# A change to a kernel

A Trainium2 kernel in raw Bass. Each change is traced through the code before it is run; then its result is given, and at the end why.

## The inputs

From the reference program:

~~~python
kernel_name = 'mk_conv_preact_d2_conv_nchw64_r2_425499'
~~~

The reference program's inputs, by name, type and shape:

~~~text
x: float32 [16, 32, 128, 128]
L0_conv_att_w1: float32 [17, 32]
L0_conv_bn_gamma: float32 [17]
L0_conv_bn_beta: float32 [17]
L0_conv_att_w2: float32 [4, 17]
L0_conv_weight: float32 [4, 32, 1, 3, 3]
L0_conv_conv1_w: float32 [32, 32]
L0_conv_conv1_b: float32 [32]
L1_conv_w_hidden: float32 [192, 32]
L1_conv_w_dw: float32 [192, 1, 3, 3]
L1_conv_norm_w: float32 [64]
L1_conv_norm_b: float32 [64]
L1_conv_w_out: float32 [32, 64]
~~~

## The kernel

This version passes the check below. Parts that the changes do not touch are left out, as marked.

~~~python
from contextlib import ExitStack
from itertools import islice
import numpy as np
import concourse.bass as bass
from concourse import mybir
EPS = 1e-5
TEMPERATURE = 30.0
X_SCALE = 256.0
TINY = 1e-30
TABLES = {"tables": (("identity", 128), ("inverse", 192), ("w_out", 64), ("cross_sign", 1)),
          "weights": (("quarter_mean", 128), ("eye", 32), ("w1", 128), ("w2", 4), ("dyn_w", 36), ("conv1", 32),
                      ("conv1_b", 1), ("gamma", 1), ("beta", 1), ("hidden_qk", 32), ("dw_qk", 9), ("hidden_v", 32),
                      ("dw_v", 9), ("norm_w", 1), ("norm_b", 1))}
def constants():
    p = np.arange(128)
    same_channel = (p[:, None] % 32 == p[None, :] % 32).astype(np.float32)
    out = {"identity": np.eye(128, dtype=np.float32), "quarter_mean": same_channel / 4}
    out["eye"] = np.tile(np.eye(32, dtype=np.float32), (4, 1))
    u, v = np.divmod(np.arange(64), 8)
    mirror = 8 * (-u % 8) + -v % 8
    real = np.flatnonzero(mirror == np.arange(64))
    pairs = np.flatnonzero(mirror > np.arange(64))
# ... lines 23 to 28 left out
        dy, dx = tap // 3, tap % 3
# ... lines 30 to 32 left out
    row, tap = np.divmod(np.arange(72), 9)
# ... lines 34 to 38 left out
    out["inverse"] = np.tile(inverse, (4, 1)).astype(np.float32)
    out["cross_sign"] = np.tile(cross_sign, (4, 1)).astype(np.float32)
    return out
def build(nc, t, out):
    f32, f16 = mybir.dt.float32, mybir.dt.float16
    ALU, ACT, X_AXIS = mybir.AluOpType, mybir.ActivationFunctionType, mybir.AxisListType.X
    x = t["x"]
    NB, C, H, W = x.shape
    PIX = H * W
    Q = 4
    QPIX = PIX // Q
    NCH = QPIX // 512
    WP = W + 2
    HALF = H // 2 + 2
    BAND = H // Q + 2
    WIN = 100
    LAST = 2 * NB - 1
    SUMS = 6
    def dram(name, shape, dt):
        return nc.dram_tensor(name, shape, dt, kind="Internal").ap()
    x2_d = dram("x2_d", [NB, C, PIX], f32)
    xn_d = dram("xn_d", [NB, 2, C, H + 2, WP], f16)
    ctx = ExitStack()
    with ctx:
        def sb(name, cols, dt=f32, rows=128):
            return ctx.enter_context(nc.sbuf_tensor(name, [rows, cols], dt))[:, :]
        banks = [ctx.enter_context(nc.psum_tensor(f"bank{i}", [128, 512], f32))[:, :] for i in range(8)]
        def semaphore(name):
            return ctx.enter_context(nc.semaphore(name))
        def positive(value):
            return not isinstance(value, int) or value > 0
        s_small_in = semaphore("small_in")
        s_x_in = [semaphore(f"x_in{s}") for s in range(3)]
        s_x2_out = [semaphore(f"x2_out{s}") for s in range(3)]
        s_pads_stored = semaphore("pads_stored")
        s_xn_out = semaphore("xn_out")
        s_transforms_in = semaphore("transforms_in")
        s_xs_in = [semaphore(f"xs_in{s}") for s in range(3)]
        s_res_in = semaphore("res_in")
        s_out_stored = semaphore("out_stored")
        s_x_edges = semaphore("x_edges")
        s_pads_zero = semaphore("pads_zero")
        s_pool_consts = semaphore("pool_consts")
        s_win_room = semaphore("win_room")
        s_prep = semaphore("prep")
        s_prep_qk = semaphore("prep_qk")
        s_prep_v = semaphore("prep_v")
        s_qk_t = semaphore("qk_t")
        s_v_t = semaphore("v_t")
        s_hidden_hi = semaphore("hidden_hi")
        s_v_hi = semaphore("v_hi")
        s_low_qk = semaphore("low_qk")
        s_low_parts = semaphore("low_parts")
        s_taps_mm = semaphore("taps_mm")
        s_taps = semaphore("taps")
        s_g_mm = semaphore("g_mm")
        s_g_ready = semaphore("g_ready")
        s_st = {k: semaphore(f"st{k}") for k in (1, 2)}
        s_mv = semaphore("mv")
        s_mean_mm = semaphore("mean_mm")
        s_dev = semaphore("dev")
        s_dev_sq = semaphore("dev_sq")
        s_varq = semaphore("varq")
        s_var_mm = semaphore("var_mm")
        s_ve = semaphore("ve")
        s_rstd = semaphore("rstd")
        s_neg_mean = semaphore("neg_mean")
        s_centred = semaphore("centred")
        s_halo_zero = semaphore("halo_zero")
        s_shift1 = semaphore("shift1")
        s_quarter_xn = semaphore("quarter_xn")
        s_pooled_mm = semaphore("pooled_mm")
        s_pooled = semaphore("pooled")
        s_hid_mm = semaphore("hid_mm")
        s_hid = semaphore("hid")
        s_hid_relu = semaphore("hid_relu")
        s_logit_mm = semaphore("logit_mm")
        s_neg_max = semaphore("neg_max")
        s_neg_max_t = semaphore("neg_max_t")
        s_gate_exp = semaphore("gate_exp")
        s_gate_den = semaphore("gate_den")
        s_gate = semaphore("gate")
        s_chan_scale = semaphore("chan_scale")
        s_exps = semaphore("exps")
        s_exp_inv = semaphore("exp_inv")
        s_att = semaphore("att")
        s_att_mm = semaphore("att_mm")
        s_att_all = semaphore("att_all")
        s_agg = semaphore("agg")
        s_taps_w = semaphore("taps_w")
        s_conv_w = semaphore("conv_w")
        s_conv_mm = semaphore("conv_mm")
        s_x2_ready = semaphore("x2_ready")
        s_scale2 = semaphore("scale2")
        s_shift2 = semaphore("shift2")
        s_xh_ready = semaphore("xh_ready")
        s_x2n_ready = semaphore("x2n_ready")
        s_xl_ready = semaphore("xl_ready")
        s_win_ready = semaphore("win_ready")
        s_hidden_mm = semaphore("hidden_mm")
        s_h_ready = semaphore("h_ready")
        s_q_mm = semaphore("q_mm")
        s_q_copied = semaphore("q_copied")
        s_k_mm = semaphore("k_mm")
        s_prod_ready = semaphore("prod_ready")
        s_spectrum = semaphore("spectrum")
        s_inverse_mm = semaphore("inverse_mm")
        s_y_ready = semaphore("y_ready")
        s_pixel_stats = semaphore("pixel_stats")
        s_y_centred = semaphore("y_centred")
        s_var_eps = semaphore("var_eps")
        s_root = semaphore("root")
        s_y_norm = semaphore("y_norm")
        s_turned = semaphore("turned")
        s_t_copied = semaphore("t_copied")
        s_v_mm = semaphore("v_mm")
        s_gated = semaphore("gated")
        s_project_mm = semaphore("project_mm")
        s_res_done = semaphore("res_done")
        def at(ap, offset, *dims):
            return bass.AP(tensor=ap.tensor, offset=ap.offset + offset, ap=[ap.ap[0]] + [list(d) for d in dims])
# ... lines 160 to 167 left out
        WORDS = 53200
        arena = sb("arena", WORDS)
        top = [0]
        def take(cols, dt=f32):
            words = cols if dt == f32 else (cols + 1) // 2
            if words >= 16:
                top[0] = -(-top[0] // 16) * 16
            a = arena[:, top[0]:top[0] + words]
            top[0] += words
            assert top[0] <= WORDS, top[0]
            return a if dt == f32 else a.bitcast(dt)
# ... lines 179 to 187 left out
        hidden_w = take(128, f16)
        v_w = take(9 * 64, f16)
        powers = take(8)
        tiny = {n: take(c) for n, c in (("v_scale", 1), ("v_shift", 1), ("pixel_stats", 96), ("var_eps", 32), ("rstd", 32))}
        phases = top[0]
        xq = [take(BAND * W) for _ in range(3)]
        x2_1, x2_2 = [take(QPIX) for _ in range(2)]
# ... lines 195 to 206 left out
        st1, st2 = take(6 * NCH), take(6 * NCH)
        tiny |= {n: take(c) for n, c in (
            ("mv", 4), ("mean", 2), ("dev", 2), ("dev_sq", 2), ("varq", 2), ("ve", 2), ("rstds", 2), ("neg_mean", 1),
            ("x2_bias0", 1), ("x2_bias1", 1), ("shift1", 1), ("scale2", 1), ("shift2", 1),
            ("quarter_xn", 1), ("pooled", 1), ("hid", 1), ("hid_relu", 1), ("neg_max", 1), ("neg_max_t", 1), ("exps", 4),
            ("exp_sum", 1), ("exp_inv", 1), ("att", 4), ("att_all", 4), ("gate_exp", 1), ("gate_den", 1), ("gate", 1),
            ("chan_scale", 1), ("agg", 9), ("gammas", 1), ("qk_max", 1), ("qk_inv", 1), ("qk_back", 1),
# ... lines 214 to 220 left out
        Y = take(64 * 64)
        gated = [take(512) for _ in range(2)]
        res = take(2048)
        xs_late = take(HALF * WP, f16)
        top[0] = max(top[0], stage1_end)
        xs = [take(HALF * WP, f16) for _ in range(2)] + [xs_late]
        G_q = take(64 * 64)
        G_k = take(64 * 64)
        win = [take(1632, f16) for _ in range(3)]
        block = ctx.enter_context(nc.Block())
        def image(b):
            return b if 0 <= b < NB else None
        def psum_of(t, r):
            return banks[r] if t == 0 else banks[(4, 5, 6, 0)[r]]
        PIECES = ((0, 0), (0, 1), (0, 2), (0, 3), (1, 3), (1, 0), (1, 1), (1, 2))
        def columns(k):
            t, r = PIECES[k]
            return slice(1024 * r + 512 * t, 1024 * r + 512 * t + 512)
        @block.sync
        def _(sp):
# ... lines 241 to 252 left out
            def store_xn(b):
                for part, buf in ((0, xh), (1, xl)):
                    rows = xn_d[b, part, :, 1:H + 1, :].rearrange("ch (r c y) w -> ch r c (y w)", r=4, c=4)
                    for c in range(4):
                        sp.dma_start(rows[:, :, c, :], buf[32 * c:32 * c + 32, :].rearrange("p (r e) -> p r e", r=4)).then_inc(
                            s_xn_out, 16)
            def load_transforms():
                for buf, name in ((spectra, "spectra"), (row_mask, "row_mask"), (tap_rows, "tap_rows")):
                    rows, cols = t[name].shape
                    sp.dma_start(buf[0:rows, 0:cols], t[name]).then_inc(s_transforms_in, 16)
            def load_xs(u, paced=True):
                b, half = divmod(u, 2)
                for g in range(4):
                    src = xn_d[b, g % 2, :, half * (H // 2):half * (H // 2) + HALF, :].rearrange("c h w -> c (h w)")
                    sp.dma_start(xs[u % 3][32 * g:32 * g + 32, :], src).then_inc(s_xs_in[u % 3], 16)
                    if paced:
                        sp.wait_ge(s_xs_in[u % 3], 64 * (u // 3) + 16 * (g + 1))
            for name, pack in packs.items():
                sp.dma_start(pack, t[name]).then_inc(s_small_in, 16)
            sp.wait_ge(s_x_edges, 6)
            load_x(0, range(Q))
            load_transforms()
# ... lines 275 to 278 left out
            for b in range(-1, NB + 2):
# ... lines 280 to 284 left out
                if prev is not None:
                    sp.wait_ge(s_x2_ready, NCH * b)
                    store_x2(prev)
                if later is not None:
                    load_x(later, (2, 3))
                if b == NB + 1:
                    load_xs(1, paced=False)
                if older is not None:
                    sp.wait_ge(s_xl_ready, 4 * (older + 1))
                    store_xn(older)
                if b == NB - 3:
                    sp.wait_ge(s_xn_out, 128 * (older + 1))
                    sp.wait_ge(s_pads_stored, 32)
                    load_xs(0, paced=False)
            def image_rows(base, b, half, jr, s):
                first = (half * 8 + 2 * s + jr) * 8 * W
                return base[b, :, half * (PIX // 2):(half + 1) * (PIX // 2)].rearrange(
                    "c (l r) -> c l r", l=2)[:, :, first - half * (PIX // 2):first - half * (PIX // 2) + 8 * W]
            def load_res(u, pair):
                for s in range(2):
                    p0 = 64 * pair + 32 * s
                    sp.dma_start(res[p0:p0 + 32, :].rearrange("p (l r) -> p l r", l=2),
                                 image_rows(x2_d, u // 2, u % 2, pair, s)).then_inc(s_res_in, 16)
            def store_res(u):
                y = out.rearrange("b c h w -> b c (h w)")
                sp.wait_ge(s_res_done, 4 * (u + 1))
                for part in range(4):
                    pair, s = divmod(part, 2)
                    sp.dma_start(image_rows(y, u // 2, u % 2, pair, s),
                                 res[32 * part:32 * part + 32, :].rearrange("p (l r) -> p l r", l=2)).then_inc(s_out_stored, 16)
                    sp.wait_ge(s_out_stored, 64 * u + 16 * (part + 1))
            sp.wait_ge(s_xn_out, 128 * NB)
            load_res(0, 0)
            load_res(0, 1)
            for u in range(1, LAST + 1):
                if u < LAST:
                    sp.wait_ge(s_hidden_mm, 32 * u + 1)
                    load_xs(u + 1)
                store_res(u - 1)
                sp.wait_ge(s_inverse_mm, 4 * u + 3)
                load_res(u, 0)
                sp.wait_ge(s_res_in, 64 * u + 32)
                load_res(u, 1)
            store_res(LAST)
            sp.wait_ge(s_out_stored, 64 * 2 * NB)
        @block.gpsimd
        def _(pool):
            pool.memset(powers, -0.5).then_inc(s_pool_consts, 1)
            pool.memset(ones_row, 1.0).then_inc(s_pool_consts, 1)
            for s in range(3):
                pool.memset(xq[s][0:32, 0:W], 0.0).then_inc(s_x_edges, 1)
                pool.wait_ge(s_x_edges, 2 * s + 1)
                pool.memset(xq[s][96:128, (BAND - 1) * W:BAND * W], 0.0).then_inc(s_x_edges, 1)
                pool.wait_ge(s_x_edges, 2 * s + 2)
            pool.wait_ge(s_prep_v, 1)
            pool.memset(xh.bitcast(f32), 0.0).then_inc(s_pads_zero, 1)
            pool.memset(xl.bitcast(f32), 0.0).then_inc(s_pads_zero, 1)
            for s in range(3):
                pool.memset(win[s][:, 16 * WIN:1632].bitcast(f32), 0.0).then_inc(s_win_room, 1)
            pool.wait_ge(s_pool_consts, 2)
            pool.wait_ge(s_pads_zero, 2)
            pool.wait_ge(s_win_room, 3)
            for b in range(-1, NB + 1):
                pool.wait_ge(s_ve, b + 2)
                pool.tensor_tensor(tiny["rstds"], tiny["ve"], powers[:, 0:2], ALU.pow).then_inc(s_rstd, 1)
                pool.wait_ge(s_rstd, b + 2)
                if b + 1 < NB:
                    pool.wait_ge(s_centred, 4 * (b + 1) + 1)
                    pool.memset(xq[(b + 1) % 3][0:32, 0:W], 0.0).then_inc(s_halo_zero, 1)
                    pool.wait_ge(s_halo_zero, 2 * (b + 1) + 1)
# ... lines 355 to 361 left out
                    pool.tensor_tensor(tiny["rstd"][:, slot], tiny["var_eps"][:, slot], powers, ALU.pow).then_inc(s_root, 1)
# ... lines 363 to 366 left out
        def _(pe):
# ... lines 368 to 405 left out
            TAPS = ((0, 1), (0, 0), (0, 2), (1, 0), (1, 2), (2, 0), (2, 2), (1, 1), (2, 1))
# ... lines 407 to 463 left out
            def v_chunk(u, k, jr, groups, between):
# ... lines 465 to 469 left out
                for tap in range(9):
                    dy, dx = tap // 3, tap % 3
                    for s in range(2):
                        row = 8 * (2 * s + jr) + dy
                        mm = pe.matmul(v_banks[chunk % 3][64 * s:64 * s + 64, :], v_w[:, 64 * tap:64 * tap + 64],
                                       at(xs[u % 3], row * WP + 32 * k + dx, [32 * WP, 2], [WP, 8], [1, 32]),
                                       start=tap == 0, stop=tap == 8)
                    if (tap + 1) * groups // 9 > tap * groups // 9:
                        between()
                mm.then_inc(s_v_mm, 1)
            def turn(u, k, jr):
                pe.wait_ge(s_y_norm, 8 * u + 2 * k + jr + 1)
# ... lines 482 to 494 left out
            def front(u, tail):
                groups = iter(range(32 if u is not None else 0))
                def hidden(n=1):
                    for g in islice(groups, n):
                        hidden_group(u, g, banks[0:4] if tail is None else ring_banks)
                if tail is None:
                    hidden(8)
                    beside(NB, 5)
                    hidden(8)
                    beside(NB, 7)
                    hidden(16)
                    return
                hidden(3)
                for k in range(4):
                    v_chunk(tail, k, 1, (5, 5, 4, 3)[k], hidden)
                    if k > 0:
                        project(tail, k - 1)
                    turn(tail, k, 0)
                    if k < 3:
                        v_chunk(tail, k + 1, 0, (5, 4, 3)[k], hidden)
                    if k < 3 or u is None:
                        turn(tail, k, 1)
# ... lines 517 to 583 left out
        def _(act):
# ... lines 585 to 588 left out
            act.activation(v_w[:, 0:512], banks[7], ACT.Copy)
            act.activation(v_w[:, 512:576], banks[0][:, 0:64], ACT.Copy).then_inc(s_v_hi, 1)
            stats_psum = banks[7]
            def evacuate(b, k):
                if k == 0 and b > 2:
                    act.wait_ge(s_xl_ready, 4 * (b - 2))
                t, r = PIECES[k]
                act.wait_ge(s_conv_mm, NCH * b + (r + 1 if t == 0 else 8))
                act.activation(x2[b % 3][:, columns(k)], psum_of(t, r), ACT.Identity, bias=tiny[f"x2_bias{b % 2}"]).then_inc(s_x2_ready, 1)
            def centre_x(b, i):
                if b is not None:
                    act.wait_ge(s_neg_mean, b + 1)
                    piece = xq[b % 3][:, (0, 9, 17, 25)[i] * W:(9, 17, 25, 34)[i] * W]
                    act.activation(piece, piece, ACT.Identity, bias=tiny["neg_mean"]).then_inc(s_centred, 1)
            def norm(b, i):
                if b is not None:
                    act.wait_ge(s_shift2, b + 1)
                    act.wait_ge(s_x2_out[b % 3], 64 * (b // 3 + 1))
                    piece = x2[b % 3][:, QPIX // 2 * i:QPIX // 2 * (i + 1)]
                    act.activation(piece, piece, ACT.Identity, bias=tiny["shift2"], scale=tiny["scale2"]).then_inc(s_x2n_ready, 1)
            def high(b, i):
                if b is not None:
                    rows = slice(16 * i, 16 * i + 16)
                    act.wait_ge(s_x2n_ready, 2 * b + 1 + i)
                    if b == 0:
                        act.wait_ge(s_pads_stored, 32)
                    if b > 0:
                        act.wait_ge(s_xn_out, 128 * b)
                    act.activation(xh.rearrange("p (h w) -> p h w", w=WP)[:, rows, 1:W + 1],
                                   x2[b % 3].rearrange("p (h w) -> p h w", w=W)[:, rows, :], ACT.Copy).then_inc(s_xh_ready, 1)
# ... lines 619 to 655 left out
                if here is not None:
                    for k in range(4, NCH):
                        evacuate(here, k)
            high(NB - 2, 0)
            high(NB - 2, 1)
            h_rows = hwin.rearrange("p (c j) -> p c j", j=128)
            Y_out = Y.rearrange("p (s c j) -> p c s j", s=2, j=32)
            def windows_out(u, g, ring):
                pr, k = g // 4, g % 4
                first = 64 * (pr // 4) + 32 * (pr // 2 % 2) + 8 * k + 4 * (pr % 2)
                act.wait_ge(s_hidden_mm, 32 * u + g + 1)
                act.activation(h_rows[0:WIN, :, first:first + 4],
                               ring[g % len(ring)][0:WIN, :].rearrange("p (i c) -> p c i", i=4), ACT.Copy).then_inc(s_h_ready, 1)
            def turned_out(u, k, jr):
                act.wait_ge(s_turned, 8 * u + 2 * k + jr + 1)
                if k > 0:
                    act.wait_ge(s_project_mm, 4 * u + k)
                for lam in range(2):
                    ins = act.activation(at(gated[jr], 256 * lam, [32, 8], [8, 4], [1, 8]),
                                         at(banks[4], 64 * lam, [8, 8], [128, 4], [1, 8]), ACT.Identity,
                                         bias=tiny["v_shift"], scale=tiny["v_scale"])
                ins.then_inc(s_t_copied, 1)
            def front(u, tail):
                groups = iter(range(32 if u is not None else 0))
                def some(n):
                    for g in islice(groups, n):
                        windows_out(u, g, banks[0:4] if tail is None else ring_banks)
                if tail is None:
                    some(16)
                    norm(NB - 1, 0)
                    norm(NB - 1, 1)
                    some(8)
                    high(NB - 1, 0)
                    some(8)
                    high(NB - 1, 1)
                    act.wait_ge(s_xl_ready, 4 * (NB - 1))
                    return
                for p, groups_before in enumerate((8, 5, 5, 4, 4, 3, 3)):
                    some(groups_before)
                    turned_out(tail, p // 2, p % 2)
                if u is None:
                    turned_out(tail, 3, 1)
            def spectral(u, tail):
                for m in range(8):
                    act.wait_ge(s_q_mm, 8 * u + m + 1)
                    if positive(16 * u + 2 * m - 2):
                        act.wait_ge(s_prod_ready, 16 * u + 2 * m - 2)
                    act.activation(q_sb[m % 2], q_bank, ACT.Copy).then_inc(s_q_copied, 1)
                    if m == 0 and tail is not None:
                        turned_out(tail, 3, 1)
                    if m in (3, 5):
                        inverse_out(u, m // 2 - 1)
                inverse_out(u, 2)
                inverse_out(u, 3)
            def inverse_out(u, e):
                if u == 0 and e == 0:
                    act.wait_ge(s_xl_ready, 4 * NB)
                act.wait_ge(s_inverse_mm, 4 * u + e + 1)
                for c in range(4):
                    act.activation(Y_out[:, 16 * e + c:16 * e + 16:4, :, :],
                                   i_banks(e)[c][:, 256 * (e % 2):256 * (e % 2) + 256].rearrange("p (c s j) -> p c s j", s=2, j=32),
                                   ACT.Copy).then_inc(s_y_ready, 1)
            front(0, None)
            spectral(0, None)
            act.wait_ge(s_xn_out, 128 * NB)
            for b in range(NB - 1):
                for half in (1, 0):
                    u = 2 * b + 2 - half
# ... lines 724 to 729 left out
        def _(dve):
            T = tiny
# ... lines 732 to 770 left out
            dve.tensor_scalar(T["v_scale"], small["norm_w"], T["v_back"], None, ALU.mult)
            dve.tensor_scalar(T["v_shift"], small["norm_b"], T["v_back"], None, ALU.mult)
# ... lines 773 to 782 left out
            def first_stats(b, pieces):
                if b is not None:
                    dve.wait_ge(s_x_in[b % 3], 64 * (b // 3 + 1))
                    for k in pieces:
                        dve.bn_stats(st1[:, 6 * k:6 * k + 6], xq[b % 3][:, W + 512 * k:W + 512 * k + 512]).then_inc(s_st[1], 1)
            def second_stats(b, pieces):
                if b is not None:
                    for k in pieces:
                        dve.wait_ge(s_x2_ready, NCH * b + k + 1)
                        dve.bn_stats(st2[:, 6 * k:6 * k + 6], x2[b % 3][:, columns(k)]).then_inc(s_st[2], 1)
            def low(b, i):
                if b is not None:
                    dve.wait_ge(s_xh_ready, 2 * b + 1 + i // 2)
                    rows = slice(8 * i, 8 * i + 8)
                    padded = lambda a: a.rearrange("p (h w) -> p h w", w=WP)[:, rows, 1:W + 1]
                    dve.tensor_tensor(padded(xl), x2[b % 3].rearrange("p (h w) -> p h w", w=W)[:, rows, :], padded(xh),
                                      ALU.subtract).then_inc(s_xl_ready, 1)
            def aggregate(turn, prev, after):
                if prev is not None:
# ... lines 802 to 813 left out
                dve.tensor_copy(T["mean"], stats_bank[:, 0:2])
# ... lines 815 to 819 left out
            def variance_eps(turn):
                dve.wait_ge(s_var_mm, turn)
                dve.tensor_scalar(T["ve"], stats_bank[:, 2:4], EPS, None, ALU.add).then_inc(s_ve, 1)
            def shifts(turn, prev, after):
                dve.wait_ge(s_rstd, turn)
                if prev is not None:
                    dve.tensor_scalar(T["scale2"], T["rstds"][:, 0:1], X_SCALE, None, ALU.mult).then_inc(s_scale2, 1)
                    dve.wait_ge(s_scale2, prev + 1)
                    dve.scalar_tensor_tensor(T["shift2"], T["mean"][:, 0:1], -1.0, T["scale2"], ALU.mult, ALU.mult).then_inc(s_shift2, 1)
                if after is not None:
                    dve.scalar_tensor_tensor(T["shift1"], T["mean"][:, 1:2], -1.0, T["rstds"][:, 1:2], ALU.mult, ALU.mult).then_inc(s_shift1, 1)
                    dve.wait_ge(s_shift1, after + 1)
                    dve.scalar_tensor_tensor(T["quarter_xn"], T["mv"][:, 2:3], T["rstds"][:, 1:2], T["shift1"], ALU.mult,
                                             ALU.add).then_inc(s_quarter_xn, 1)
# ... lines 834 to 909 left out
                first_stats(later, range(1, 3))
                weights(after)
                first_stats(later, range(3, NCH))
            for i in range(4):
                low(NB - 2, i)
            Y4 = Y.rearrange("p (s c j) -> p s c j", s=2, j=32)
            over = lambda a: a.rearrange("p (s j) -> p s j", s=2).unsqueeze(2).broadcast_to([128, 2, 64, 4])
            def window(u, r):
                if positive(32 * u + 4 * (r - 2)):
                    dve.wait_ge(s_hidden_mm, 32 * u + 4 * (r - 2))
                if r == 0:
                    dve.wait_ge(s_xs_in[u % 3], 64 * (u // 3 + 1))
                dve.tensor_copy(win[(8 * u + r) % 3][:, 0:16 * WIN].rearrange("p (j y x) -> p j y x", y=10, x=10),
                                     at(xs[u % 3], 8 * r * WP, [8, 16], [WP, 10], [1, 10])).then_inc(s_win_ready, 1)
            def pixel_stats(u, p):
                if p == 0:
                    dve.wait_ge(s_y_ready, 16 * (u + 1))
                for s in range(2):
                    for j in range(0, 4, 2):
                        first = 24 * (p % 4) + 12 * s + 3 * j
                        ins = dve.bn_stats(T["pixel_stats"][:, first:first + 6], at(Y, 2048 * s + 4 * p + j, [32, 64], [1, 2]))
                ins.then_inc(s_pixel_stats, 1)
            def variance(u, p):
                dve.wait_ge(s_pixel_stats, 8 * u + p + 1)
                slot = slice(8 * (p % 4), 8 * (p % 4) + 8)
                dve.tensor_scalar(T["var_eps"][:, slot], at(T["pixel_stats"], 24 * (p % 4) + 2, [3, 8]), 1.0 / 64, EPS, ALU.mult,
                                  ALU.add).then_inc(s_var_eps, 1)
# ... lines 937 to 946 left out
                dve.tensor_tensor(piece, piece, over(T["rstd"][:, slot]), ALU.mult).then_inc(s_y_norm, 1)
            def gate(u, k, jr):
                dve.wait_ge(s_t_copied, 8 * u + 2 * k + jr + 1)
                dve.wait_ge(s_v_mm, 8 * u + 2 * k + jr + 1)
                dve.tensor_tensor(gated[jr], gated[jr], v_banks[(2 * k + jr) % 3], ALU.mult).then_inc(s_gated, 1)
            def residual(u, k):
                dve.wait_ge(s_project_mm, 4 * u + k + 1)
                if k == 0:
                    dve.wait_ge(s_res_in, 64 * (u + 1))
                piece = at(res, 32 * k, [1024, 2], [W, 8], [1, 32])
                dve.tensor_tensor(piece, banks[6].rearrange("p (l r w) -> p l r w", l=2, r=8), piece, ALU.add).then_inc(s_res_done, 1)
            def front(u, tail):
                rows = iter(range(3, 8) if u is not None else ())
                def windows(n=1):
                    for r in islice(rows, n):
                        window(u, r)
                if tail is None:
                    second_stats(NB - 1, range(4, NCH))
                    aggregate(NB + 2, NB - 1, None)
                    windows(1)
                    quarter_variance(NB + 2, None)
                    variance_eps(NB + 2)
                    shifts(NB + 2, NB - 1, None)
                    windows(4)
                    for i in range(4):
                        low(NB - 1, i)
                    return
                pixel_stats(tail, 0)
                variance(tail, 0)
                centre(tail, 0)
                pixel_stats(tail, 1)
                variance(tail, 1)
                scale(tail, 0)
                windows()
                centre(tail, 1)
                pixel_stats(tail, 2)
                variance(tail, 2)
                scale(tail, 1)
                windows()
                for p in range(8):
                    if p < 7 or u is None:
                        gate(tail, p // 2, p % 2)
                    if p < 5:
                        pixel_stats(tail, p + 3)
                        variance(tail, p + 3)
                    if p > 0:
                        windows()
                    if p < 6:
                        centre(tail, p + 2)
                        scale(tail, p + 2)
                    if p in (2, 4, 6):
                        residual(tail, p // 2 - 1)
            def spectrum(u, m):
                first = 1024 * (m % 4)
                dve.wait_ge(s_prod_ready, 16 * u + 2 * m + 2)
                dve.scalar_tensor_tensor(at(prod, first, [512, 2], [1, 128]), at(prod, first + 384, [512, 2], [1, 128]),
# ... lines 1003 to 1005 left out
            def spectral(u, tail):
                for n in range(16):
                    m, quad = n // 2, n % 2
                    if quad == 0:
                        dve.wait_ge(s_q_copied, 8 * u + m + 1)
                        dve.wait_ge(s_k_mm, 8 * u + m + 1)
                        if positive(4 * u + m // 2 - 1):
                            dve.wait_ge(s_inverse_mm, 4 * u + m // 2 - 1)
                    first = 1024 * (m % 4) + 512 * quad
                    dve.tensor_tensor(prod[:, first:first + 512].rearrange("p (a b x) -> p a b x", a=2, b=2),
                                      at(k_banks[m % 2], 256 * quad, [128, 2], [0, 2], [1, 128]),
                                      at(q_sb[m % 2], 256 * quad, [0, 2], [128, 2], [1, 128]), ALU.mult).then_inc(s_prod_ready, 1)
                    if quad == 1 and m < 6:
                        spectrum(u, m)
                    if n == 1 and tail is not None:
                        gate(tail, 3, 1)
                    if n == 5 and tail is not None:
                        residual(tail, 3)
                if u < LAST:
                    for r in range(3):
                        window(u + 1, r)
            dve.wait_ge(s_win_room, 3)
            for r in range(3):
                window(0, r)
            front(0, None)
# ... lines 1031 to 1036 left out
def kernel(**inputs):
# ... lines 1038 to 1040 left out
    def padded(v, rows):
        return np.pad(v, ((0, rows - v.shape[0]), (0, 0)))
    def column(v):
        return v.reshape(-1, 1)
# ... lines 1045 to 1048 left out
    arrays = {
# ... lines 1050 to 1052 left out
        "dyn_w": np.tile(dyn.transpose(1, 0, 2, 3).reshape(32, 36), (4, 1)),
        "conv1": np.tile(a["L0_conv_conv1_w"].T, (4, 1)),
        "conv1_b": np.tile(column(a["L0_conv_conv1_b"]), (4, 1)),
# ... lines 1056 to 1058 left out
        "hidden_v": np.tile(hidden[128:], (2, 1)), "dw_v": np.tile(dw[128:], (2, 1)),
        "norm_w": np.tile(column(a["L1_conv_norm_w"]), (2, 1)), "norm_b": np.tile(column(a["L1_conv_norm_b"]), (2, 1)),
# ... lines 1061 to 1067 left out
    t = {n: nc.dram_tensor(f"{n}_in", v.shape, mybir.dt.from_np(v.dtype), kind="ExternalInput").ap() for n, v in arrays.items()}
    out = nc.dram_tensor("out", a["x"].shape, mybir.dt.float32, kind="ExternalOutput").ap()
# ... lines 1070 to 1073 left out
~~~

## The check

Each version is built for the chip and then run in the instruction-level simulator with its race detector on. The run must end, and the outputs must be finite and agree with the reference within bounds. A version can fail by a data race, a semaphore race, a deadlock, NaN or inf, wrong values, a read of memory that it has not written, or a refusal by the build. The simulator fills memory that was never written with NaN and refuses most reads of bytes that still belong to an earlier tile.

## Change 1, to the kernel above

~~~diff
--- before.py
+++ after.py
@@ -54,6 +54,9 @@
     WIN = 100
     LAST = 2 * NB - 1
     SUMS = 6
+    EARLY = 2
+    TOP = 42
+    HALVES = 2 * (NB - EARLY)
     def dram(name, shape, dt):
         return nc.dram_tensor(name, shape, dt, kind="Internal").ap()
     x2_d = dram("x2_d", [NB, C, PIX], f32)
@@ -73,13 +76,15 @@
         s_pads_stored = semaphore("pads_stored")
         s_xn_out = semaphore("xn_out")
         s_transforms_in = semaphore("transforms_in")
-        s_xs_in = [semaphore(f"xs_in{s}") for s in range(3)]
+        s_top_in = [semaphore(f"top_in{s}") for s in range(2)]
+        s_bottom_in = [semaphore(f"bottom_in{s}") for s in range(2)]
         s_res_in = semaphore("res_in")
+        s_half_in = semaphore("half_in")
         s_out_stored = semaphore("out_stored")
         s_x_edges = semaphore("x_edges")
         s_pads_zero = semaphore("pads_zero")
         s_pool_consts = semaphore("pool_consts")
-        s_win_room = semaphore("win_room")
+        s_half_pads = semaphore("half_pads")
         s_prep = semaphore("prep")
         s_prep_qk = semaphore("prep_qk")
         s_prep_v = semaphore("prep_v")
@@ -134,6 +139,9 @@
         s_xh_ready = semaphore("xh_ready")
         s_x2n_ready = semaphore("x2n_ready")
         s_xl_ready = semaphore("xl_ready")
+        s_half_norm = semaphore("half_norm")
+        s_half_high = semaphore("half_high")
+        s_half_low = semaphore("half_low")
         s_win_ready = semaphore("win_ready")
         s_hidden_mm = semaphore("hidden_mm")
         s_h_ready = semaphore("h_ready")
@@ -188,7 +196,7 @@
         hidden_w = take(128, f16)
         v_w = take(9 * 64, f16)
         powers = take(8)
-        tiny = {n: take(c) for n, c in (("v_scale", 1), ("v_shift", 1), ("pixel_stats", 96), ("var_eps", 32), ("rstd", 32))}
+        tiny = {n: take(c) for n, c in (("v_scale", 1), ("v_shift", 1), ("pixel_stats", 96), ("var_eps", 32), ("rstd", 32), ("scale2", NB), ("shift2", NB))}
         phases = top[0]
         xq = [take(BAND * W) for _ in range(3)]
         x2_1, x2_2 = [take(QPIX) for _ in range(2)]
@@ -207,7 +215,7 @@
         st1, st2 = take(6 * NCH), take(6 * NCH)
         tiny |= {n: take(c) for n, c in (
             ("mv", 4), ("mean", 2), ("dev", 2), ("dev_sq", 2), ("varq", 2), ("ve", 2), ("rstds", 2), ("neg_mean", 1),
-            ("x2_bias0", 1), ("x2_bias1", 1), ("shift1", 1), ("scale2", 1), ("shift2", 1),
+            ("x2_bias0", 1), ("x2_bias1", 1), ("shift1", 1),
             ("quarter_xn", 1), ("pooled", 1), ("hid", 1), ("hid_relu", 1), ("neg_max", 1), ("neg_max_t", 1), ("exps", 4),
             ("exp_sum", 1), ("exp_inv", 1), ("att", 4), ("att_all", 4), ("gate_exp", 1), ("gate_den", 1), ("gate", 1),
             ("chan_scale", 1), ("agg", 9), ("gammas", 1), ("qk_max", 1), ("qk_inv", 1), ("qk_back", 1),
@@ -221,12 +229,13 @@
         Y = take(64 * 64)
         gated = [take(512) for _ in range(2)]
         res = take(2048)
-        xs_late = take(HALF * WP, f16)
+        half_x2 = take(2048)
         top[0] = max(top[0], stage1_end)
-        xs = [take(HALF * WP, f16) for _ in range(2)] + [xs_late]
+        xs = [take(HALF * WP, f16) for _ in range(2)]
+        half_high, half_low = [take(16 * WP, f16) for _ in range(2)]
         G_q = take(64 * 64)
         G_k = take(64 * 64)
-        win = [take(1632, f16) for _ in range(3)]
+        win = [take(16 * WIN, f16) for _ in range(3)]
         block = ctx.enter_context(nc.Block())
         def image(b):
             return b if 0 <= b < NB else None
@@ -260,13 +269,17 @@
                 for buf, name in ((spectra, "spectra"), (row_mask, "row_mask"), (tap_rows, "tap_rows")):
                     rows, cols = t[name].shape
                     sp.dma_start(buf[0:rows, 0:cols], t[name]).then_inc(s_transforms_in, 16)
-            def load_xs(u, paced=True):
-                b, half = divmod(u, 2)
+            def load_xs(u, landed, first, last, at_once):
+                b, h = divmod(u, 2)
                 for g in range(4):
-                    src = xn_d[b, g % 2, :, half * (H // 2):half * (H // 2) + HALF, :].rearrange("c h w -> c (h w)")
-                    sp.dma_start(xs[u % 3][32 * g:32 * g + 32, :], src).then_inc(s_xs_in[u % 3], 16)
-                    if paced:
-                        sp.wait_ge(s_xs_in[u % 3], 64 * (u // 3) + 16 * (g + 1))
+                    src = xn_d[b, g % 2, :, h * (H // 2) + first:h * (H // 2) + last, :].rearrange("c h w -> c (h w)")
+                    sp.dma_start(xs[u % 2][32 * g:32 * g + 32, first * WP:last * WP], src).then_inc(landed[u % 2], 16)
+                    if (g + 1) % at_once == 0:
+                        sp.wait_ge(landed[u % 2], 64 * (u // 2) + 16 * (g + 1))
+            def load_top(u, at_once):
+                load_xs(u, s_top_in, 0, TOP, at_once)
+            def load_bottom(u, at_once):
+                load_xs(u, s_bottom_in, TOP, HALF, at_once)
             for name, pack in packs.items():
                 sp.dma_start(pack, t[name]).then_inc(s_small_in, 16)
             sp.wait_ge(s_x_edges, 6)
@@ -287,24 +300,26 @@
                     store_x2(prev)
                 if later is not None:
                     load_x(later, (2, 3))
-                if b == NB + 1:
-                    load_xs(1, paced=False)
-                if older is not None:
+                if older is not None and older < EARLY:
                     sp.wait_ge(s_xl_ready, 4 * (older + 1))
                     store_xn(older)
-                if b == NB - 3:
-                    sp.wait_ge(s_xn_out, 128 * (older + 1))
+                if b in (NB - 3, NB + 1):
+                    u = (b - NB + 3) // 4
+                    sp.wait_ge(s_xn_out, 128)
                     sp.wait_ge(s_pads_stored, 32)
-                    load_xs(0, paced=False)
+                    load_top(u, 8)
+                    load_bottom(u, 8)
             def image_rows(base, b, half, jr, s):
                 first = (half * 8 + 2 * s + jr) * 8 * W
                 return base[b, :, half * (PIX // 2):(half + 1) * (PIX // 2)].rearrange(
                     "c (l r) -> c l r", l=2)[:, :, first - half * (PIX // 2):first - half * (PIX // 2) + 8 * W]
-            def load_res(u, pair):
-                for s in range(2):
-                    p0 = 64 * pair + 32 * s
-                    sp.dma_start(res[p0:p0 + 32, :].rearrange("p (l r) -> p l r", l=2),
+            def load_res(u):
+                for part in range(4):
+                    pair, s = divmod(part, 2)
+                    sp.dma_start(res[32 * part:32 * part + 32, :].rearrange("p (l r) -> p l r", l=2),
                                  image_rows(x2_d, u // 2, u % 2, pair, s)).then_inc(s_res_in, 16)
+                    if s == 1:
+                        sp.wait_ge(s_res_in, 64 * u + 16 * (part + 1))
             def store_res(u):
                 y = out.rearrange("b c h w -> b c (h w)")
                 sp.wait_ge(s_res_done, 4 * (u + 1))
@@ -313,18 +328,48 @@
                     sp.dma_start(image_rows(y, u // 2, u % 2, pair, s),
                                  res[32 * part:32 * part + 32, :].rearrange("p (l r) -> p l r", l=2)).then_inc(s_out_stored, 16)
                     sp.wait_ge(s_out_stored, 64 * u + 16 * (part + 1))
-            sp.wait_ge(s_xn_out, 128 * NB)
-            load_res(0, 0)
-            load_res(0, 1)
+            def load_half(u):
+                b, h = divmod(u + 2 * EARLY, 2)
+                if u > 0:
+                    sp.wait_ge(s_half_low, 2 * u)
+                for g in range(4):
+                    first = (64 * h + 16 * g) * W
+                    sp.dma_start(half_x2[32 * g:32 * g + 32, :], x2_d[b, :, first:first + 16 * W]).then_inc(s_half_in, 16)
+                    if g in (1, 3):
+                        sp.wait_ge(s_half_in, 64 * u + 16 * (g + 1))
+            def store_half(u):
+                b, h = divmod(u + 2 * EARLY, 2)
+                done = 128 * EARLY + 128 * u
+                if u == 0:
+                    sp.wait_ge(s_half_pads, 2)
+                sp.wait_ge(s_half_low, 2 * (u + 1))
+                for part, buf in ((0, half_high), (1, half_low)):
+                    for g in range(4):
+                        first = 1 + 64 * h + 16 * g
+                        sp.dma_start(xn_d[b, part, :, first:first + 16, :].rearrange("c h w -> c (h w)"),
+                                     buf[32 * g:32 * g + 32, :]).then_inc(s_xn_out, 16)
+                        if g == 3:
+                            sp.wait_ge(s_xn_out, done + 64 * (part + 1))
+            for s in range(3):
+                sp.wait_ge(s_x2_out[s], 64 * len(range(s, NB, 3)))
+            sp.wait_ge(s_shift2, NB)
+            load_half(0)
             for u in range(1, LAST + 1):
+                sp.wait_ge(s_inverse_mm, 4 * u - 1)
+                if u > 1:
+                    load_bottom(u, 2)
+                load_res(u - 1)
+                if u <= HALVES:
+                    store_half(u - 1)
+                if u < HALVES:
+                    load_half(u)
                 if u < LAST:
-                    sp.wait_ge(s_hidden_mm, 32 * u + 1)
-                    load_xs(u + 1)
+                    sp.wait_ge(s_v_mm, 8 * u)
+                    sp.wait_ge(s_xn_out, 128 * EARLY + 128 * min(u, HALVES))
+                    load_top(u + 1, 1)
                 store_res(u - 1)
-                sp.wait_ge(s_inverse_mm, 4 * u + 3)
-                load_res(u, 0)
-                sp.wait_ge(s_res_in, 64 * u + 32)
-                load_res(u, 1)
+            sp.wait_ge(s_inverse_mm, 4 * LAST + 4)
+            load_res(LAST)
             store_res(LAST)
             sp.wait_ge(s_out_stored, 64 * 2 * NB)
         @block.gpsimd
@@ -339,11 +384,11 @@
             pool.wait_ge(s_prep_v, 1)
             pool.memset(xh.bitcast(f32), 0.0).then_inc(s_pads_zero, 1)
             pool.memset(xl.bitcast(f32), 0.0).then_inc(s_pads_zero, 1)
-            for s in range(3):
-                pool.memset(win[s][:, 16 * WIN:1632].bitcast(f32), 0.0).then_inc(s_win_room, 1)
+            for buf in (half_high, half_low):
+                pool.memset(buf.bitcast(f32), 0.0).then_inc(s_half_pads, 1)
             pool.wait_ge(s_pool_consts, 2)
             pool.wait_ge(s_pads_zero, 2)
-            pool.wait_ge(s_win_room, 3)
+            pool.wait_ge(s_half_pads, 2)
             for b in range(-1, NB + 1):
                 pool.wait_ge(s_ve, b + 2)
                 pool.tensor_tensor(tiny["rstds"], tiny["ve"], powers[:, 0:2], ALU.pow).then_inc(s_rstd, 1)
@@ -472,7 +517,7 @@
                     for s in range(2):
                         row = 8 * (2 * s + jr) + dy
                         mm = pe.matmul(v_banks[chunk % 3][64 * s:64 * s + 64, :], v_w[:, 64 * tap:64 * tap + 64],
-                                       at(xs[u % 3], row * WP + 32 * k + dx, [32 * WP, 2], [WP, 8], [1, 32]),
+                                       at(xs[u % 2], row * WP + 32 * k + dx, [32 * WP, 2], [WP, 8], [1, 32]),
                                        start=tap == 0, stop=tap == 8)
                     if (tap + 1) * groups // 9 > tap * groups // 9:
                         between()
@@ -591,7 +636,10 @@
             stats_psum = banks[7]
             def evacuate(b, k):
                 if k == 0 and b > 2:
-                    act.wait_ge(s_xl_ready, 4 * (b - 2))
+                    act.wait_ge(s_x2_out[b % 3], 64 * (b // 3))
+                    act.wait_ge(s_st[2], NCH * (b - 2))
+                    if b - 3 < EARLY:
+                        act.wait_ge(s_xl_ready, 4 * (b - 2))
                 t, r = PIECES[k]
                 act.wait_ge(s_conv_mm, NCH * b + (r + 1 if t == 0 else 8))
                 act.activation(x2[b % 3][:, columns(k)], psum_of(t, r), ACT.Identity, bias=tiny[f"x2_bias{b % 2}"]).then_inc(s_x2_ready, 1)
@@ -601,13 +649,13 @@
                     piece = xq[b % 3][:, (0, 9, 17, 25)[i] * W:(9, 17, 25, 34)[i] * W]
                     act.activation(piece, piece, ACT.Identity, bias=tiny["neg_mean"]).then_inc(s_centred, 1)
             def norm(b, i):
-                if b is not None:
+                if b is not None and b < EARLY:
                     act.wait_ge(s_shift2, b + 1)
                     act.wait_ge(s_x2_out[b % 3], 64 * (b // 3 + 1))
                     piece = x2[b % 3][:, QPIX // 2 * i:QPIX // 2 * (i + 1)]
-                    act.activation(piece, piece, ACT.Identity, bias=tiny["shift2"], scale=tiny["scale2"]).then_inc(s_x2n_ready, 1)
+                    act.activation(piece, piece, ACT.Identity, bias=tiny["shift2"][:, b:b + 1], scale=tiny["scale2"][:, b:b + 1]).then_inc(s_x2n_ready, 1)
             def high(b, i):
-                if b is not None:
+                if b is not None and b < EARLY:
                     rows = slice(16 * i, 16 * i + 16)
                     act.wait_ge(s_x2n_ready, 2 * b + 1 + i)
                     if b == 0:
@@ -656,8 +704,6 @@
                 if here is not None:
                     for k in range(4, NCH):
                         evacuate(here, k)
-            high(NB - 2, 0)
-            high(NB - 2, 1)
             h_rows = hwin.rearrange("p (c j) -> p c j", j=128)
             Y_out = Y.rearrange("p (s c j) -> p c s j", s=2, j=32)
             def windows_out(u, g, ring):
@@ -681,20 +727,29 @@
                     for g in islice(groups, n):
                         windows_out(u, g, banks[0:4] if tail is None else ring_banks)
                 if tail is None:
-                    some(16)
-                    norm(NB - 1, 0)
-                    norm(NB - 1, 1)
-                    some(8)
-                    high(NB - 1, 0)
-                    some(8)
-                    high(NB - 1, 1)
-                    act.wait_ge(s_xl_ready, 4 * (NB - 1))
+                    for s in (1, 2):
+                        act.wait_ge(s_x2_out[s], 64 * len(range(s, NB, 3)))
+                    act.wait_ge(s_st[2], NCH * (NB - 1))
+                    some(32)
                     return
                 for p, groups_before in enumerate((8, 5, 5, 4, 4, 3, 3)):
                     some(groups_before)
                     turned_out(tail, p // 2, p % 2)
                 if u is None:
                     turned_out(tail, 3, 1)
+            def norm_half(u, i):
+                if u < HALVES:
+                    b, piece = u // 2 + EARLY, half_x2[:, 1024 * i:1024 * i + 1024]
+                    act.wait_ge(s_shift2, b + 1)
+                    act.wait_ge(s_half_in, 64 * (u + 1))
+                    act.activation(piece, piece, ACT.Identity, bias=tiny["shift2"][:, b:b + 1], scale=tiny["scale2"][:, b:b + 1]).then_inc(
+                        s_half_norm, 1)
+            def high_half(u, i):
+                if u < HALVES:
+                    act.wait_ge(s_half_norm, 2 * u + i + 1)
+                    act.wait_ge(s_xn_out, 128 * EARLY + 128 * u)
+                    act.activation(half_high.rearrange("p (h w) -> p h w", w=WP)[:, 8 * i:8 * i + 8, 1:W + 1],
+                                   half_x2[:, 1024 * i:1024 * i + 1024].rearrange("p (h w) -> p h w", w=W), ACT.Copy).then_inc(s_half_high, 1)
             def spectral(u, tail):
                 for m in range(8):
                     act.wait_ge(s_q_mm, 8 * u + m + 1)
@@ -703,13 +758,18 @@
                     act.activation(q_sb[m % 2], q_bank, ACT.Copy).then_inc(s_q_copied, 1)
                     if m == 0 and tail is not None:
                         turned_out(tail, 3, 1)
+                    if m in (1, 4):
+                        norm_half(u, m // 4)
+                    if m in (2, 6):
+                        high_half(u, m // 4)
                     if m in (3, 5):
                         inverse_out(u, m // 2 - 1)
                 inverse_out(u, 2)
                 inverse_out(u, 3)
             def inverse_out(u, e):
                 if u == 0 and e == 0:
-                    act.wait_ge(s_xl_ready, 4 * NB)
+                    act.wait_ge(s_x2_out[0], 64 * len(range(0, NB, 3)))
+                    act.wait_ge(s_st[2], NCH * NB)
                 act.wait_ge(s_inverse_mm, 4 * u + e + 1)
                 for c in range(4):
                     act.activation(Y_out[:, 16 * e + c:16 * e + 16:4, :, :],
@@ -717,7 +777,7 @@
                                    ACT.Copy).then_inc(s_y_ready, 1)
             front(0, None)
             spectral(0, None)
-            act.wait_ge(s_xn_out, 128 * NB)
+            act.wait_ge(s_xn_out, 128 * EARLY)
             for b in range(NB - 1):
                 for half in (1, 0):
                     u = 2 * b + 2 - half
@@ -791,7 +851,7 @@
                         dve.wait_ge(s_x2_ready, NCH * b + k + 1)
                         dve.bn_stats(st2[:, 6 * k:6 * k + 6], x2[b % 3][:, columns(k)]).then_inc(s_st[2], 1)
             def low(b, i):
-                if b is not None:
+                if b is not None and b < EARLY:
                     dve.wait_ge(s_xh_ready, 2 * b + 1 + i // 2)
                     rows = slice(8 * i, 8 * i + 8)
                     padded = lambda a: a.rearrange("p (h w) -> p h w", w=WP)[:, rows, 1:W + 1]
@@ -823,9 +883,9 @@
             def shifts(turn, prev, after):
                 dve.wait_ge(s_rstd, turn)
                 if prev is not None:
-                    dve.tensor_scalar(T["scale2"], T["rstds"][:, 0:1], X_SCALE, None, ALU.mult).then_inc(s_scale2, 1)
+                    dve.tensor_scalar(T["scale2"][:, prev:prev + 1], T["rstds"][:, 0:1], X_SCALE, None, ALU.mult).then_inc(s_scale2, 1)
                     dve.wait_ge(s_scale2, prev + 1)
-                    dve.scalar_tensor_tensor(T["shift2"], T["mean"][:, 0:1], -1.0, T["scale2"], ALU.mult, ALU.mult).then_inc(s_shift2, 1)
+                    dve.scalar_tensor_tensor(T["shift2"][:, prev:prev + 1], T["mean"][:, 0:1], -1.0, T["scale2"][:, prev:prev + 1], ALU.mult, ALU.mult).then_inc(s_shift2, 1)
                 if after is not None:
                     dve.scalar_tensor_tensor(T["shift1"], T["mean"][:, 1:2], -1.0, T["rstds"][:, 1:2], ALU.mult, ALU.mult).then_inc(s_shift1, 1)
                     dve.wait_ge(s_shift1, after + 1)
@@ -910,17 +970,17 @@
                 first_stats(later, range(1, 3))
                 weights(after)
                 first_stats(later, range(3, NCH))
-            for i in range(4):
-                low(NB - 2, i)
             Y4 = Y.rearrange("p (s c j) -> p s c j", s=2, j=32)
             over = lambda a: a.rearrange("p (s j) -> p s j", s=2).unsqueeze(2).broadcast_to([128, 2, 64, 4])
             def window(u, r):
                 if positive(32 * u + 4 * (r - 2)):
                     dve.wait_ge(s_hidden_mm, 32 * u + 4 * (r - 2))
                 if r == 0:
-                    dve.wait_ge(s_xs_in[u % 3], 64 * (u // 3 + 1))
+                    dve.wait_ge(s_top_in[u % 2], 64 * (u // 2 + 1))
+                if r == TOP // 8:
+                    dve.wait_ge(s_bottom_in[u % 2], 64 * (u // 2 + 1))
                 dve.tensor_copy(win[(8 * u + r) % 3][:, 0:16 * WIN].rearrange("p (j y x) -> p j y x", y=10, x=10),
-                                     at(xs[u % 3], 8 * r * WP, [8, 16], [WP, 10], [1, 10])).then_inc(s_win_ready, 1)
+                                     at(xs[u % 2], 8 * r * WP, [8, 16], [WP, 10], [1, 10])).then_inc(s_win_ready, 1)
             def pixel_stats(u, p):
                 if p == 0:
                     dve.wait_ge(s_y_ready, 16 * (u + 1))
@@ -968,8 +1028,6 @@
                     variance_eps(NB + 2)
                     shifts(NB + 2, NB - 1, None)
                     windows(4)
-                    for i in range(4):
-                        low(NB - 1, i)
                     return
                 pixel_stats(tail, 0)
                 variance(tail, 0)
@@ -996,6 +1054,12 @@
                         scale(tail, p + 2)
                     if p in (2, 4, 6):
                         residual(tail, p // 2 - 1)
+            def low_half(u, i):
+                if u < HALVES:
+                    dve.wait_ge(s_half_high, 2 * u + i + 1)
+                    padded = lambda a: a.rearrange("p (h w) -> p h w", w=WP)[:, 8 * i:8 * i + 8, 1:W + 1]
+                    dve.tensor_tensor(padded(half_low), half_x2[:, 1024 * i:1024 * i + 1024].rearrange("p (h w) -> p h w", w=W),
+                                      padded(half_high), ALU.subtract).then_inc(s_half_low, 1)
             def spectrum(u, m):
                 first = 1024 * (m % 4)
                 dve.wait_ge(s_prod_ready, 16 * u + 2 * m + 2)
@@ -1021,10 +1085,12 @@
                         gate(tail, 3, 1)
                     if n == 5 and tail is not None:
                         residual(tail, 3)
+                    if n == 9:
+                        low_half(u, 0)
                 if u < LAST:
                     for r in range(3):
                         window(u + 1, r)
-            dve.wait_ge(s_win_room, 3)
+                low_half(u, 1)
             for r in range(3):
                 window(0, r)
             front(0, None)
~~~

### Trace

1. The hunks in order.
   - Constants EARLY=2, TOP=42, HALVES=2(NB-2).
   - `s_xs_in[3]` becomes `s_top_in[2]` and `s_bottom_in[2]`. `s_half_in`, `s_half_pads` and `s_half_norm/high/low` are new, and `s_win_room` goes.
   - `scale2`, `shift2` move below `phases`, NB columns each.
   - `xs_late` becomes `half_x2` (2048 words), `xs` has two buffers, `half_high`/`half_low` are new, and `win` shrinks from 1632 to 1600 columns.
   - SP: `load_xs` is split, `store_xn` runs only for images 0 and 1, `load_half`/`store_half` are added, and the loop is reordered.
   - Pool: the memset of the `win` room is replaced by memsets of the half buffers.
   - PE: `v_chunk` uses `xs[u % 2]`.
   - ACT: waits in `evacuate`, `front` and `inverse_out` change; `norm_half` and `high_half` are added.
   - DVE: indexed scales, window waits and `low_half`.

2. Shapes. `NCH * b + ... 8` and the row splits fit H=W=128, so QPIX=4096, HALF=66, WP=130. `later`, `prev=b-1` and `older=b-2` follow from the waits. The old code evaluated `older + 1` at b=NB-3, so NB is at least 5.

3. Does the window split cover its rows? Window r reads rows 8r to 8r+9. r=4 ends at 41, inside the top. r=5 reads 40 to 49 and waits `s_bottom_in`, since 42//8=5. Closed.

4. Counts of the loads. Units 0 and 1 come from b=NB-3 (u=0) and b=NB+1 (u=1) with `at_once` 8, so there is no inner wait. Each raises its slot by 64. Unit 2 top is loaded at u=1 and waits up to 128 on slot 0. Unit 2 bottom is loaded at u=2. The last top is LAST, loaded at u=LAST-1, and its bottom at u=LAST. The DVE waits of 64(u//2+1) match.

5. Can the wait `s_xn_out >= 128` be met by image 1's stores? `store_xn(1)` waits for `s_xl_ready` 8. That needs `high(1)`, which waits for `s_xn_out` 128. Image 1's increments therefore start after image 0's are all in. No semaphore race.

6. Overwrite of `xs`. `load_top(u+1)` replaces unit u-1 after `s_v_mm` 8u, which is all eight chunks of u-1. `load_bottom(u)` replaces unit u-2 after `s_inverse_mm` 4u-1. Those multiplies of unit u-1 follow the front in which u-2's chunks run, and TensorE's matmuls complete in program order.

7. DRAM order. After iteration u, halves 0 to u-1 are stored, meaning units 4 to u+3. `load_top(u+1)` needs nothing beyond its image's other half, at most unit u+2, and waits 256+128·min(u,HALVES). Each `store_half` gives 8·16=128. The stored rows 1+64h+16g tile rows 1 to 128. Ordered.

8. Is there a cycle? At u=1, SP needs inverse 3. ACT `norm_half(0)` needs `load_half(0)`, issued before the loop. `store_half(u-1)` needs `s_half_low` 2u, whose last increment follows windows 0 to 2 of unit u; these need only the top loaded in iteration u-1. `load_half(u)` precedes the waits on `s_v_mm` 8u and `s_res_done` 4u, so `norm_half(u)` in spectral(u) is fed. `high_half(u)` needs `s_xn_out` 256+128u, given by `store_half(u-1)` before the wait on `s_v_mm`. No cycle appears.

9. Residual. `residual(u-1,0)` waits `s_res_in` 64u, given by `load_res(u-1)` in iteration u. The earlier `store_res(u-2)` waited for each of its stores, so `res` is free.

10. Half buffers. `half_x2` is reloaded after `s_half_low` 2u, which implies the high reads. `half_high` and `half_low` are rewritten after the stores landed. Their memset of 1040 words is waited for by Pool and then by SP through `s_half_pads`. SBUF fp32 and f16 operands are legal here.

11. First write of `half_x2`. It lies where `xs_late` lay, between `phases` and `stage1_end`, over stage 1 memory. The removed `sp.wait_ge(s_xn_out, 128 * NB)` stood before the old accesses. The new guards are all `s_x2_out` and `s_shift2 >= NB`. Is `store_xn(1)`, still reading `xh` and `xl`, ordered before `load_half(0)`? SP's only earlier wait on that semaphore is 128. The value 256 is first required by ACT, in `high_half(0, 0)`, which itself follows `load_half(0)`. The Trainium skill's DMA page says two DMAs are ordered only by the completion semaphore. No printed wait for 256 on `s_xn_out` orders them. Whether the bytes coincide depends on left-out take lines; ACT's kept `s_xn_out` wait just before the first write of `gated` suggests the stage 2 buffers near it do reach `xh` or `xl`. This stays open and points to a race.

12. `res` by contrast: `load_res(0)` follows inverse 3, which depends on later `q_copied` steps, behind ACT's `high_half(0,0)` wait at m=2. That is covered.

13. `evacuate`. Image b waits for the store of b-3 and for `s_st[2]` 8(b-2), the statistics of b-3, plus `s_xl_ready` for images 0 and 1. The removed norm/high/low readers of later images are gone as well. Closed. The tail waits list slots 1 and 2 before spectral and slot 0 before Y; their match to the overlays rests on left-out lines.

14. The `win` room. Before, columns 1600 to 1631 were zeroed and DVE waited for `s_win_room`. DVE writes only 0 to 1599. Who read the rest? Only the hidden matmuls read `win`. Sixteen windows stand 100 apart; a 128-column stationary read for the last covers 1500 to 1627, which fits 1632 exactly as padding. ACT reads only `[0:WIN]` rows of the result, as such an over-wide read would want. The diff leaves `hidden_group` unchanged, and its lines are left out.

15. If that read is 128 wide, what follows? Each `win` is now 800 words, a multiple of 16, so the buffers touch. The last window of buffer s would read 28 columns of the next buffer. DVE `window(u, r+1)` waits only for `s_hidden_mm` 32u+4(r-1), which does not cover the groups of r. PE's read and DVE's write would be unordered. If the read is 100 wide, nothing happens. An out-of-range slice would instead show at the build.

16. Scales. `scale2[:, prev]` and `shift2[:, prev]` are written before `s_shift2` prev+1. Readers wait b+1. They lie below `phases`, so nothing overlays them.

17. Weighing. The counts, the reuse of `xs` and the DRAM order close. Two places lost a guard: the first load of `half_x2` with no wait for 256 on `s_xn_out`, and the removed room behind `win`. Both depend on left-out lines, and both would show as unordered accesses. The `win` one would come first, in the first hidden groups. A narrow forecast of a data race, with a pass close behind.

Verdict before the run: it fails with a data race (chance of passing: 46 in 100).

### Result

The version passed the check. It also gave the right result on a Trainium2 chip.

## Why change 1 passed

A near version failed with a semaphore race:

~~~text
SemaphoreRace: SP (I-232) waits for semaphore $110 xs_in0 >= 64, which can be met by SP (I-223) (incremented it to 16), SP (I-224) (incremented it to 32), SP (I-225) (incremented it to 48), SP (I-226) (incremented it to 64) and also by SP (I-227) (incremented it to 80), SP (I-228) (incremented it to 96), SP (I-229) (incremented it to 112), SP (I-230) (incremented it to 128): on hardware the wait may pass after either.
~~~

From that version to this one (the hunks that bear on the fault; 5 others are left out):

~~~diff
--- before.py
+++ after.py
@@ -77,5 +77,6 @@
         s_xn_out = semaphore("xn_out")
         s_transforms_in = semaphore("transforms_in")
-        s_xs_in = [semaphore(f"xs_in{s}") for s in range(2)]
+        s_top_in = [semaphore(f"top_in{s}") for s in range(2)]
+        s_bottom_in = [semaphore(f"bottom_in{s}") for s in range(2)]
         s_res_in = semaphore("res_in")
         s_half_in = semaphore("half_in")
@@ -269,12 +270,15 @@
                     rows, cols = t[name].shape
                     sp.dma_start(buf[0:rows, 0:cols], t[name]).then_inc(s_transforms_in, 16)
-            def load_xs(u, first, last, wait_for):
+            def load_xs(u, landed, first, last, at_once):
                 b, h = divmod(u, 2)
-                done = 128 * (u // 2) + (64 if first else 0)
                 for g in range(4):
                     src = xn_d[b, g % 2, :, h * (H // 2) + first:h * (H // 2) + last, :].rearrange("c h w -> c (h w)")
-                    sp.dma_start(xs[u % 2][32 * g:32 * g + 32, first * WP:last * WP], src).then_inc(s_xs_in[u % 2], 16)
-                    if positive(done + 16 * (g + 1 - wait_for)) and wait_for < 2 + g:
-                        sp.wait_ge(s_xs_in[u % 2], done + 16 * (g + 1 - wait_for))
+                    sp.dma_start(xs[u % 2][32 * g:32 * g + 32, first * WP:last * WP], src).then_inc(landed[u % 2], 16)
+                    if (g + 1) % at_once == 0:
+                        sp.wait_ge(landed[u % 2], 64 * (u // 2) + 16 * (g + 1))
+            def load_top(u, at_once):
+                load_xs(u, s_top_in, 0, TOP, at_once)
+            def load_bottom(u, at_once):
+                load_xs(u, s_bottom_in, TOP, HALF, at_once)
             for name, pack in packs.items():
                 sp.dma_start(pack, t[name]).then_inc(s_small_in, 16)
@@ -304,6 +308,6 @@
                     sp.wait_ge(s_xn_out, 128)
                     sp.wait_ge(s_pads_stored, 32)
-                    load_xs(u, 0, TOP, 4)
-                    load_xs(u, TOP, HALF, 4)
+                    load_top(u, 8)
+                    load_bottom(u, 8)
             def image_rows(base, b, half, jr, s):
                 first = (half * 8 + 2 * s + jr) * 8 * W
@@ -972,6 +976,8 @@
                 if positive(32 * u + 4 * (r - 2)):
                     dve.wait_ge(s_hidden_mm, 32 * u + 4 * (r - 2))
-                if r in (0, TOP // 8):
-                    dve.wait_ge(s_xs_in[u % 2], 128 * (u // 2) + (64 if r == 0 else 128))
+                if r == 0:
+                    dve.wait_ge(s_top_in[u % 2], 64 * (u // 2 + 1))
+                if r == TOP // 8:
+                    dve.wait_ge(s_bottom_in[u % 2], 64 * (u // 2 + 1))
                 dve.tensor_copy(win[(8 * u + r) % 3][:, 0:16 * WIN].rearrange("p (j y x) -> p j y x", y=10, x=10),
                                      at(xs[u % 2], 8 * r * WP, [8, 16], [WP, 10], [1, 10])).then_inc(s_win_ready, 1)
~~~

The most fragile place is the split of each `xs` load into a top and a bottom, both in flight at the prefetch.

In the near version both parts counted on one `s_xs_in` slot. Its bottom call had `done` = 64, and at g = 3 with `wait_for` 4 it issued a wait for 64. That is likely I-232. The message names I-223 to I-226, likely the four top loads, and I-227 to I-230, likely the four bottom loads, as able to meet it. A DMA's parts land independently, so a mixed count of 64 does not say which loads are done. The message shows the race. The Trainium skill's DMA page gives the chip rule: when DMAs in flight share a semaphore, one can fill another's count.

Here `s_top_in` and `s_bottom_in` are separate. Four loads of 16 make exactly 64 on each. `(g + 1) % at_once` with 8 gives no prefetch wait, and DVE waits at r == 0 and r == `TOP // 8`, for 64·(u//2+1). In the loop, `load_top(u + 1, 1)` waits for each load and `load_bottom(u, 2)` for each pair, so each wait asks for everything issued on that semaphore. The waits in `load_res`, `load_half` and `store_half` also ask for full counts. Unit 0's loads are waited for before unit 2 reuses the slot.

The trace in hindsight. Steps 14 and 15 carried the forecast. They took the old room of 1632 columns as evidence of a 128-column stationary read, then built a race on that. The printed code shows only that DVE writes `0:16 * WIN` and ACT reads `[0:WIN, :]`. No printed line reads past column 1600, and the clean run makes such a read unlikely.

Step 11 said `half_x2` lies below `stage1_end`. The line `top[0] = max(top[0], stage1_end)` places only what follows it, so the overlap with `xh` or `xl` was assumed. It is true that no printed wait for 256 on `s_xn_out` precedes `load_half(0)`. The detector reported no conflict there, though the run does not tell whether disjoint bytes or an unseen order is the reason.

Step 8 says the top of unit u is loaded in iteration u-1. For u = 1 it is the prefetch at b = NB+1.

Step 4 counted 64 per slot but never asked which DMAs in flight could meet each wait. That question closes the real risk.

To carry over. When one load is split into two parts in flight together, check for each wait whether every increment it does not count is ordered after the wait or after the increments it counts, and give each part its own semaphore if one part must be awaited alone. Call a removed padding or a reused buffer a fault only when a printed read or an established overlap shows it.
